# A change to a kernel

A Trainium2 kernel in raw Bass. Each change is traced through the code before it is run; then its result is given, and at the end why.

## The inputs

From the reference program:

~~~python
kernel_name = 'mk_recurrent_d1_jaxref_r8_e7a584'
_drawn_inputs = setup_inputs
def setup_inputs(seed: int=0):
    np.random.seed(seed)
    _w = jnp.asarray
    def _L0_attn_setup():
        import jax, jax.numpy as jnp
        import numpy as np
        DIM = 512
        N_HEADS = 32
        HEAD_DIM = DIM // N_HEADS
        key = jax.random.key(seed)
        k0, k1, k2, k3, k4 = jax.random.split(key, 5)
        B, T = (2, 256)
        x = jax.random.normal(k0, (B, T, DIM), dtype=jnp.float32)
        s = 1.0 / np.sqrt(DIM)
        wq = jax.random.normal(k1, (DIM, DIM), dtype=jnp.float32) * s
        wk = jax.random.normal(k2, (DIM, HEAD_DIM), dtype=jnp.float32) * s
        wv = jax.random.normal(k3, (DIM, HEAD_DIM), dtype=jnp.float32) * s
        wo = jax.random.normal(k4, (DIM, DIM), dtype=jnp.float32) * s
        return {'x': x, 'wq': wq, 'wk': wk, 'wv': wv, 'wo': wo}
    _L0_attn_in = _L0_attn_setup()
    def _L0_ffn_setup():
        import jax, jax.numpy as jnp
        import numpy as np
        THRESHOLD = 3.0
        def _ste_quant_rows(a):
            scale = jnp.max(jnp.abs(a), axis=-1, keepdims=True) / 127.0
            scale = jnp.maximum(scale, 1e-08)
            q = jnp.clip(jnp.round(a / scale), -127.0, 127.0) * scale
            return a + jax.lax.stop_gradient(q - a)
        def _linear8bit(x, W, b):
            col_max = jnp.max(jnp.abs(x), axis=tuple(range(x.ndim - 1)))
            outlier = col_max > THRESHOLD
            x_in = jnp.where(outlier, 0.0, x)
            x_out = jnp.where(outlier, x, 0.0)
            y = _ste_quant_rows(x_in) @ _ste_quant_rows(W).T
            y = y + x_out @ W.T + b
            return y
        key = jax.random.key(seed)
        k1, k2, k3, k4, k5 = jax.random.split(key, 5)
        dim1, dim2 = (512, 2048)
        x = jax.random.normal(k1, (4, 256, dim1), dtype=jnp.float32)
        W1 = jax.random.normal(k2, (dim2, dim1), dtype=jnp.float32) * 0.02
        b1 = jax.random.normal(k3, (dim2,), dtype=jnp.float32) * 0.01
        W2 = jax.random.normal(k4, (dim1, dim2), dtype=jnp.float32) * 0.02
        b2 = jax.random.normal(k5, (dim1,), dtype=jnp.float32) * 0.01
        return {'x': x, 'W1': W1, 'b1': b1, 'W2': W2, 'b2': b2}
    _L0_ffn_in = _L0_ffn_setup()
    _d = {'L0_attn_x': _L0_attn_in['x'], 'L0_attn_wq': _L0_attn_in['wq'], 'L0_attn_wk': _L0_attn_in['wk'], 'L0_attn_wv': _L0_attn_in['wv'], 'L0_attn_wo': _L0_attn_in['wo'], 'L0_ffn_W1': _L0_ffn_in['W1'], 'L0_ffn_b1': _L0_ffn_in['b1'], 'L0_ffn_W2': _L0_ffn_in['W2'], 'L0_ffn_b2': _L0_ffn_in['b2']}
    _x0 = _d['L0_attn_x']
    _d['L0_attn_x'] = jax.random.normal(jax.random.fold_in(jax.random.key(seed), 1), (4, 512, 512), dtype=_x0.dtype)
    del _x0
    return _d
def setup_inputs(seed=0):
    import zlib
    import numpy as np
    out = dict(_drawn_inputs(seed))
    spreads = {}
    factors = {'L0_ffn_b1': 64.0, 'L0_ffn_b2': 62.185}
    for name, (base, spread) in spreads.items():
        noise = np.random.default_rng([zlib.crc32(name.encode()), seed]).standard_normal(out[name].shape)
        drawn = base * np.exp(spread * noise) if base else spread * noise
        out[name] = jnp.asarray(drawn.astype(out[name].dtype))
    for name, factor in factors.items():
        out[name] = (out[name] * factor).astype(out[name].dtype)
    return out
~~~

## The kernel

This version passes the check below. Parts that the changes do not touch are left out, as marked.

~~~python
from contextlib import ExitStack
import concourse.bass as bass
from concourse import mybir
ALU = mybir.AluOpType
ACT = mybir.ActivationFunctionType
AX_X = mybir.AxisListType.X
F32 = mybir.dt.float32
F32R = mybir.dt.float32r
BF16 = mybir.dt.bfloat16
P = 128
BANK = 512
LN_EPS = 1e-5
# ... lines 13 to 17 left out
def block_layernorm_attention_ffn(nc, x, wq, wk, wv, wo, W1, b1, W2, b2, out):
    B, T, D = x.shape
    HD = wk.shape[1]
    H = D // HD
    F = W1.shape[0]
    N = B * T
    KT = D // P
    NT = N // P
    QT = T // P
    FT = F // P
# ... lines 28 to 30 left out
    assert T == BANK and D == BANK and HD == 16 and H * HD == D
    x_rows = x.rearrange("b t d -> (b t) d")
    out_rows = out.rearrange("b t d -> (b t) d")
    xn_d = nc.dram_tensor("xn_scratch", (N, D), F32, kind="Internal").ap()
    xe_d = nc.dram_tensor("xe_scratch", (N, D), F32, kind="Internal").ap()
    so_d = nc.dram_tensor("attn_scratch", (N, D), F32, kind="Internal").ap()
    SPILL = 7
    h_d = nc.dram_tensor("h_scratch", (SPILL, P, N), F32, kind="Internal").ap()
# ... lines 39 to 41 left out
    with ExitStack() as whole:
# ... lines 43 to 47 left out
        ps = whole.enter_context(nc.psum_tensor("ps", [P, 8, BANK], F32))
# ... lines 49 to 51 left out
        b1_col = sb("b1_col", [P, FT])
        big_h = sb("big_h", [P, KT, N], F32R)
        big_l = sb("big_l", [P, KT, N], F32R)
        w1_scale = sb("w1_scale", [P, FT])
# ... lines 56 to 71 left out
        def fill_spare(i):
            spare = slice(6 * HD, P)
# ... lines 74 to 86 left out
        xth = [sp_(f"xth{i}", [P, KT, BANK], F32R) for i in range(2)]
        xtl = [sp_(f"xtl{i}", [P, KT, BANK], F32R) for i in range(2)]
# ... lines 89 to 132 left out
        def stack_queries(sp, u):
            b, f = divmod(u, KT)
            tok = slice(T * b, T * (b + 1))
            for hp in range(NPAIR):
                src = slice(2 * HD * hp, 2 * HD * (hp + 1))
                for n, part in enumerate((big_h, big_l, big_h)):
# ... lines 139 to 150 left out
        a_at = {use: n for n, use in enumerate(a_order)}
        high_at = {use: n for n, use in enumerate(u for u in a_order if u[0] in ("t", "kv", "q"))}
# ... lines 153 to 156 left out
        def tiles_of(part):
            if part < 2:
                return slice(QT // 2 * part, QT // 2 * (part + 1))
            return slice(QT * (part - 1), QT * part)
        def rows_of(g):
            return slice(QT * (g % 2), QT * (g % 2 + 1))
        with nc.Block() as block:
# ... lines 164 to 196 left out
            def _(pool):
# ... lines 198 to 207 left out
                scale = float(HD) ** -0.5
                bands = []
                for p in range(2):
                    bands += [(p, HD * p, HD, scale), (p, 2 * HD + HD * p, HD, scale),
                              (2 + p, 4 * HD + HD * p, HD, scale),
# ... lines 213 to 226 left out
                def steps_along(tile, values):
                    step(nc.gpsimd.memset(tile[:, :], 0.0))
                    for t, v in enumerate(values):
# ... lines 230 to 253 left out
            def _(act):
# ... lines 255 to 258 left out
                def normalize(g):
                    act.wait_ge(s_sh, g + 1)
                    for i in range(QT * g, QT * (g + 1) if g else QT // 2):
                        rows = xa[:, i % (2 * QT), :]
                        nc.scalar.activation(rows, rows, ACT.Identity, bias=shift[:, i:i + 1],
                                             scale=rstd[:, i:i + 1]).then_inc(s_xn, 1)
# ... lines 265 to 303 left out
            def _(dve):
# ... lines 305 to 309 left out
                def layernorm(part):
# ... lines 311 to 324 left out
                    step(nc.vector.tensor_tensor(nt_[:, r], rstd[:, r], rstd[:, r], ALU.mult))
                    step(nc.vector.tensor_tensor(nt_[:, r], nt_[:, r], ve[:, r], ALU.mult))
                    step(nc.vector.tensor_scalar(nt_[:, r], nt_[:, r], -0.5, 1.5, ALU.mult, ALU.add))
                    step(nc.vector.tensor_tensor(rstd[:, r], rstd[:, r], nt_[:, r], ALU.mult))
                    if part != 1:
                        nc.vector.scalar_tensor_tensor(out=shift[:, r], in0=mv[:, r, 0], scalar=-1.0, in1=rstd[:, r],
                                                       op0=ALU.mult, op1=ALU.mult).then_inc(s_sh, 1)
                    else:
                        dve.wait_ge(s_xn, QT // 2)
                        for i in range(QT // 2, QT):
                            nc.vector.tensor_scalar(xa[:, i, :], xa[:, i, :], mv[:, i, 0:1], rstd[:, i:i + 1],
                                                    ALU.subtract, ALU.mult).then_inc(s_xn, 1)
# ... lines 337 to 349 left out
                for kind, g, k in a_order:
                    n = a_at[(kind, g, k)]
                    if kind == "t":
# ... lines 353 to 360 left out
                        if k == KT - 1:
                            if g + 1 < B:
                                layernorm(g + 2)
                            for j in range(KT):
                                nc.vector.tensor_reduce(colmax[:, j, g:g + 1], ps[:, a_at[("t", g, j)] % 8, :], AX_X,
                                                        ALU.max, apply_absolute_value=True).then_inc(s_paf, 1)
                    if kind == "kv":
# ... lines 368 to 373 left out
                        for p in range(2):
                            step(nc.vector.tensor_scalar(km[:, g, p, :], kvh, cols[:, p:p + 1], None,
                                                         ALU.mult))
                            ins = nc.vector.scalar_tensor_tensor(out=km[:, g, p, :], in0=kvl,
                                                                 scalar=cols[:, 2 + p:3 + p],
                                                                 in1=km[:, g, p, :].bitcast(F32),
                                                                 op0=ALU.mult, op1=ALU.add)
# ... lines 381 to 388 left out
                    if kind == "b1":
                        dve.wait_ge(s_pa, n + 1)
                        nc.vector.tensor_copy(b1_col[:, :], ps[:, n % 8, 0:FT]).then_inc(s_paf, 1)
                        dve.wait_ge(s_const, ALL_READY)
                        step(nc.vector.tensor_reduce(colm[:, :], colmax[:, :, :], AX_X, ALU.max))
                        step(nc.vector.tensor_scalar(magc[:, :], colm[:, :], THRESHOLD, MAGIC, ALU.is_le,
                                                     ALU.mult))
                        for c in range(KT):
                            last = nc.vector.tensor_scalar(diag[:, c, :], ident_b[:, :], magc[:, c:c + 1], None,
                                                           ALU.mult)
# ... lines 399 to 406 left out
            def _(pe):
# ... lines 408 to 423 left out
                for kind, g, k in a_order:
# ... lines 425 to 451 left out
                    if kind == "q":
                        c = slice(P * k, P * (k + 1))
# ... lines 454 to 552 left out
        def spread_over(windows):
            return {T0 + CH * w + at: (j, k) for j, (w, steps) in enumerate(windows) for k, at in enumerate(steps)}
# ... lines 555 to 567 left out
        def projected(g, after=0):
# ... lines 569 to 582 left out
        def tail_tile(g, after=0):
# ... lines 584 to 592 left out
        misc_at = {use: n for n, use in enumerate(misc)}
# ... lines 594 to 599 left out
        def group_of(kt):
            return next(n for n, kts in enumerate(GROUPS) if kt in kts)
        with nc.Block() as block:
# ... lines 603 to 609 left out
            def quantize_x(dve, i, part):
                if part == 0:
# ... lines 612 to 614 left out
                    nc.vector.tensor_reduce(xs[:, 0:1], xm[:, :], AX_X, ALU.max,
                                            apply_absolute_value=True).then_inc(s_xst, 1)
                if part == 1:
                    dve.wait_ge(s_xst, 3 * i + 1)
                    nc.vector.tensor_scalar(xs[:, 1:2], xs[:, 0:1], 1.0 / QMAX, SCALE_MIN, ALU.mult,
# ... lines 620 to 623 left out
                if part == 3:
                    dve.wait_ge(s_xst, 3 * i + 3)
                    nc.vector.scalar_tensor_tensor(out=xm[:, :], in0=xi[:, :], scalar=xs[:, 0:1],
                                                   in1=magic_row[:, :], op0=ALU.mult,
# ... lines 628 to 681 left out
            def _(pool):
# ... lines 683 to 685 left out
                for g in range(STEPS):
                    u = unit_at(g, XMASK_AT)
                    if u >= 0:
# ... lines 689 to 691 left out
                        nc.gpsimd.tensor_tensor(xm[:, :], xi[:, :], inlier_row[:, :],
                                                ALU.mult).then_inc(s_xm, 1)
# ... lines 694 to 703 left out
                    if u >= 0:
                        pool.wait_ge(s_d2, 3 * u + 2)
                        for p, t in ((0, ta), (1, tb)):
                            r = rec[:, p, :].rearrange("p (a o) -> p a o", o=1).broadcast_to([P, T // 32, HD])
                            nc.gpsimd.tensor_tensor(ta[:, :, HD * p:HD * (p + 1)], t[:, :, 0:HD], r,
                                                    ALU.mult).then_inc(s_nm, 1)
# ... lines 710 to 768 left out
            def _(dve):
# ... lines 770 to 796 left out
                for g in range(STEPS):
                    if g < CH * U:
# ... lines 799 to 812 left out
                        nc.vector.tensor_reduce(dst, src, AX_X, ALU.max).then_inc(s_red, 1)
# ... lines 814 to 830 left out
                    if unit_at(g, W1_SCALE_AT) == U - 1:
                        dve.wait_ge(s_w1n[0], 16)
                        nc.vector.tensor_reduce(w1_rec[:, 0:1], xi[:, :], AX_X, ALU.max,
                                                apply_absolute_value=True).then_inc(s_w1st, 1)
                        dve.wait_ge(s_w1st, 1)
                        nc.vector.tensor_scalar(w1_scale[:, 0:1], w1_rec[:, 0:1], 1.0 / QMAX, SCALE_MIN, ALU.mult,
                                                ALU.max).then_inc(s_w1st, 1)
                        dve.wait_ge(s_w1st, 2)
                        nc.vector.reciprocal(w1_rec[:, 1:2], w1_scale[:, 0:1]).then_inc(s_w1st, 1)
                        dve.wait_ge(s_w1st, 3)
                        nc.vector.scalar_tensor_tensor(out=w1t_0[:, :], in0=xi[:, :], scalar=w1_rec[:, 1:2],
                                                       in1=magic_row[:, :], op0=ALU.mult,
                                                       op1=ALU.add).then_inc(s_w1m, 1)
                    if unit_at(g, W2_SCALE_AT) == U - 1:
                        dve.wait_ge(s_w2p, 16)
                        nc.vector.tensor_reduce(cst[:, 2:3], probs[0][:, 0:F], AX_X, ALU.max,
                                                apply_absolute_value=True).then_inc(s_w2st, 1)
                        dve.wait_ge(s_w2st, 1)
                        nc.vector.tensor_scalar(w2_scale[:, 0:1], cst[:, 2:3], 1.0 / QMAX, SCALE_MIN, ALU.mult,
# ... lines 850 to 867 left out
            def _(pe):
                def max_piece(u, c):
# ... lines 870 to 878 left out
                    for qt, own, p0, npar in PIECES[m]:
                        rows = slice(0, P if own else 6 * HD)
                        keys = slice(P * qt, P * qt + P) if own else slice(0, P * qt)
# ... lines 882 to 924 left out
                def project(b, j, k):
# ... lines 926 to 931 left out
                    c = slice(P * j, P * (j + 1))
# ... lines 933 to 963 left out
                            pe.wait_ge(s_red, CH * U)
                        else:
                            pe.wait_ge(s_xlo, i - NMAX + 1)
                        for k in range(KT):
                            last = nc.tensor.transpose(ps[:, MAXB[i % NMAX], P * k:P * (k + 1)],
                                                       tail_rows[:, i % 2, P * k:P * (k + 1)], ident[:, :])
                        last.then_inc(s_tt, 1)
                    if unit_at(g, W1_TURN_AT) == U - 1:
                        pe.wait_ge(s_w1r, 1)
                        pe.wait_ge(s_exp, 2 * NB * U)
                        for k in range(KT):
                            last = nc.tensor.transpose(ps[:, STB[0], P * k:P * (k + 1)], w1t_0[:, P * k:P * (k + 1)],
                                                       ident[:, :])
                        last.then_inc(s_w1t, 1)
        attn_ctx.close()
        ffn = ExitStack()
        sf = sb_in(ffn)
        ON = FT - SPILL
        h_on = sf("h_on", [P, ON, N])
        absmax = sf("absmax", [P, N])
        magic2 = sf("magic2", [P, FT])
        am2 = sf("am2", [P, NT])
        h_scale = sf("h_scale", [P, NT])
        h_rec = sf("h_rec", [P, NT])
        w1n_0 = sf("w1n0", [P, D])
        w2n = sf("w2n", [P, F])
        habs = sf("habs", [P, N])
        one = ExitStack()
        s1 = sb_in(one)
        NC = N // BANK
        w1n = [w1n_0, s1("w1n1", [P, D])]
        w1t = [w1t_0, s1("w1t_second", [P, D])]
        w1h = [w1h_0, s1("w1_high_second", [P, KT, P], F32R)]
        w1l = [w1l_0, s1("w1_low_second", [P, KT, P], F32R)]
        w2e = [s1(f"w2e{i}", [P, D]) for i in range(2)]
        w1x = s1("w1_blocks", [P, D])
        hs = [s1(f"hs{i}", [P, N]) for i in range(2)]
# ... lines 1001 to 1007 stand in the diff
        s_w2ev = sem("w2_turned")
        s_w1k, s_w1x = s_x0[0:2], s_x0[2]
        s_w1u = sem("w1_turned")
        s_w2st_d = [sem(f"w2_stored{i}") for i in range(2)]
        s_hb = sem("h_full")
        s_he = sem("h_evicted")
        s_hst = [sem(f"h_stored{i}") for i in range(2)]
        s_cm = sem("feature_max_step")
        s_c2 = sem("feature_magic_ready")
        s_ab = sem("h_abs_ready")
        s_acc = sem("absmax_step")
        s_t2 = sem("absmax_transposed")
        HB, SQ = 4, 32
        def w2_pieces(f):
            return {0: (f,), 1: (f, f + 1), 2: (f + 1,), 3: ()}[f % KT]
        def late_x(f, c):
            return range(EARLY + 2 * c - 2, EARLY + 2 * c) if f == 0 and c in (1, 2) else ()
        aux = []
        for f in range(FT):
            for c in range(NC):
                aux += [("x", i) for i in late_x(f, c)]
                if c == 2 and f == 0:
                    aux.append(("w1", 1))
        aux_at = {use: n for n, use in enumerate(aux)}
        one.close()
        two = ExitStack()
        s2 = sb_in(two)
        HALF = N // 2
        rec_row, w2_row = w2n, w1n_0
        b2_row = s2("b2_row", [P, D])
        hq = [habs[:, HALF * i:HALF * (i + 1)] for i in range(2)]
        hl_ = [s2(f"hload{i}", [P, HALF]) for i in range(2)]
        w2f = [ob[:, i, :] for i in range(2)]
        yb2 = s2("yb2", [P, 4, D])
        LB = 3
        sob = [s2(f"sob{i}", [P, D]) for i in range(LB)]
        xb = [s2(f"xb{i}", [P, D]) for i in range(LB)]
# ... lines 1045 to 1056 left out
        load_at = {m: n for n, m in enumerate(loads)}
        s_b2 = sem("b2_loaded")
        s_sc = sem("token_scale_step")
        s_bc = sem("broadcast_full")
        s_rr = sem("broadcast_evicted")
        s_rm2 = sem("first_rows_scaled")
# ... lines 1063 to 1088 left out
        REC_BANK = (0, 1, 6, 7)
        def partners(i):
            if i < HT:
                return sob[i % LB][:, :], xb[i % LB][:, :]
            return h_on[:, i - HT, 0:D], h_on[:, i - HT, D:2 * D]
# ... lines 1094 to 1101 left out
        with nc.Block() as block:
            def abs_h(act, f):
# ... lines 1104 to 1106 left out
                nc.scalar.activation(habs[:, :], h_tile(f), ACT.Abs, scale=inl2[:, f:f + 1]).then_inc(s_ab, 1)
            def h_tile(f):
                return hs[f % 2][:, :] if f < SPILL else h_on[:, f - SPILL, :]
            @block.sync
            def _(sp):
# ... lines 1112 to 1149 left out
                for f in range(FT):
# ... lines 1151 to 1162 left out
                    if f < SPILL:
                        sp.wait_ge(s_he, NC * (f + 1))
                        sp.dma_start(h_d[f, :, :], hs[f % 2][:, :]).then_inc(s_hst[f % 2], 16)
                for i in range(2):
                    sp.wait_ge(s_w1k[i], X_LOADED + 16 * (FT - 2) // 2)
                    sp.wait_ge(s_hst[i], 16 * ((SPILL + 1 - i) // 2))
                def keep_w2(m):
                    sp.wait_ge(s_v4, m + 1)
                    for n, part in enumerate((w2h, w2l)):
                        sp.dma_start(w2p_d[m, n, :, :], part[m % RB].bitcast(F32)).then_inc(s_wk[m % 2], 16)
                def bring_w2(m):
                    round_multiplied(sp, m - RB)
                    sp.wait_ge(s_wk[m % 2], 32 * FT // 2)
                    for n, part in enumerate((w2h, w2l)):
                        sp.dma_start(part[m % RB].bitcast(F32), w2p_d[m - FT, n, :, :]).then_inc(s_wb[m % RB], 16)
                def load_h(n):
                    m = loads[n]
                    hf, kk = divmod(m, FT)
                    if n >= 2:
                        sp.wait_ge(s_q1, loads[n - 2])
                    sp.dma_start(hl_[n % 2][:, :], h_d[ORDER[kk], :, HALF * hf:HALF * (hf + 1)]
                                 ).then_inc(s_hl[n % 2], 16)
                def load_last(i):
                    if LB <= i < HT:
                        sp.wait_ge(s_z, i - LB + 1)
                    if i == HT:
                        sp.wait_ge(s_q1, FT + ON - 1)
                    loaded = s_sol[i % LB] if i < HT else s_late[i - HT]
                    so_to, x_to = partners(i)
                    sp.dma_start(so_to, so_d[P * i:P * (i + 1), :]).then_inc(loaded, 16)
                    sp.dma_start(x_to, x_rows[P * i:P * (i + 1), :]).then_inc(loaded, 16)
                def store(i):
                    if i == NT - 1:
                        sp.wait_ge(s_zl, 1)
                    else:
                        sp.wait_ge(s_z, i + 1)
                    sp.dma_start(out_rows[P * i:P * (i + 1), :], yb[i % HT]).then_inc(s_out[i % (HT // 2)], 16)
# ... lines 1200 to 1206 stand in the diff
                sp.dma_start(b2_row[:, :], b2.rearrange("(o n) -> o n", o=1).broadcast_to([P, D])).then_inc(s_b2, 16)
                for i in range(2):
                    sp.wait_ge(s_obs[i], 16 * (NT // 2 - 1))
                for i in range(LB):
                    load_last(i)
                for m in range(M2):
                    if m + 1 in load_at and load_at[m + 1] + 2 < len(loads):
                        load_h(load_at[m + 1] + 2)
                    if 2 <= m < FT - 2:
                        load_w2(m + 2)
                    if m < FT:
                        keep_w2(m)
                    if FT - 2 <= m < M2 - 2:
                        bring_w2(m + 2)
                    i = m - FT - 4
                    if 0 <= i < HT:
                        store(i)
                        if i + LB < HT:
                            load_last(i + LB)
                    if FT + ON <= m:
                        for i in range(HT + (m - FT - ON) * HT // SPILL, HT + (m - FT - ON + 1) * HT // SPILL):
                            load_last(i)
                for i in range(HT, NT):
                    store(i)
                for i in range(HT // 2):
                    sp.wait_ge(s_out[i], 32 * NT // HT)
            @block.gpsimd
            def _(pool):
                nc.gpsimd.memset(absmax[:, :], 0.0).then_inc(s_acc, 1)
                def round_w1(f):
                    pool.wait_ge(s_w1m, f + 1)
                    if f == 1:
                        nc.gpsimd.tensor_tensor(w1t[f % 2][:, :], w1t[f % 2][:, :], magic_row[:, :],
                                                ALU.subtract).then_inc(s_w1r, 1)
                    else:
                        nc.gpsimd.tensor_tensor(w1n[f % 2][:, :].rearrange("p (b k i) -> p k b i", b=HB, k=KT),
                                                w1t[f % 2][:, :].rearrange("p (k b i) -> p k b i", b=HB, k=KT),
# ... lines 1244 to 1258 left out
                def bias(i):
# ... lines 1260 to 1265 left out
                for i in range(HT):
                    bias(i)
                    if i:
                        residual(i - 1)
                for i in range(HT - 1, NT - 1):
                    residual(i)
            @block.scalar
            def _(act):
                def silu(i):
                    act.wait_ge(s_y2, i + 1)
                    nc.scalar.activation(scaled(i), scaled(i), ACT.Silu).then_inc(s_g, 1)
                def high_w2(m):
                    act.wait_ge(s_v2, m + 1)
                    if m >= RB:
                        round_multiplied(act, m - RB)
                        act.wait_ge(s_wk[m % 2], 32 * (m // 2))
                    nc.scalar.copy(w2h[m % RB], w2f[m % 2]).then_inc(s_v3, 1)
                def high_w1(f):
                    if f == 1:
                        n = aux_at[("w1", f)]
                        act.wait_ge(s_aux, n + 1)
                        dst = w1h[f % 2][:, :, :].rearrange("p k f -> p (k f)")
                        rows = ps[:, 4 + n % 4, :]
                    else:
                        act.wait_ge(s_w1x, X_LOADED + 16 * HB * (f - 1))
                        act.wait_ge(s_hb, NC * (f - 1))
                        dst = w1h[f % 2][:, :, :].rearrange("p k (a j) -> p k a j", a=HB)
                        rows = w1t[f % 2][:, :].rearrange("p (a k j) -> p k a j", a=HB, k=KT)
                    nc.scalar.copy(dst, rows).then_inc(s_w1hi, 1)
                def high_x(i):
                    n = aux_at[("x", i)]
                    act.wait_ge(s_aux, n + 1)
                    nc.scalar.copy(big_h[:, :, P * i:P * (i + 1)],
                                   ps[:, 4 + n % 4, :].rearrange("p (k t) -> p k t", k=KT)).then_inc(s_xh, 1)
                for f in range(FT):
                    for c in range(NC):
                        for i in late_x(f, c):
                            high_x(i)
                        act.wait_ge(s_hb, NC * f + c + 1)
                        if c == 0 and f == 1:
                            act.wait_ge(s_obt, 16 * len(TAIL_OUT))
                        if c == 0 and 2 <= f < SPILL:
# ... lines 1308 to 1315 stand in the diff
                            abs_h(act, f - 1)
                        if c == 2 and f == 0:
# ... lines 1318 to 1324 stand in the diff
                            nc.scalar.activation(last_abs[:, t], h_tile(f)[:, t], ACT.Abs).then_inc(s_ab, 1)
# ... lines 1326 to 1331 stand in the diff
                    r = slice(BANK * c, BANK * (c + 1))
# ... lines 1333 to 1340 stand in the diff
                for m in range(M2):
                    if 1 < m < FT:
                        high_w2(m)
                    if m >= FT:
                        round_multiplied(act, m - RB)
                    if m:
                        act.wait_ge(s_q2, m)
                        nc.scalar.copy(hqh[m % RB], hq[m % 2]).then_inc(s_q3, 1)
                    if 0 <= m - FT - 2 < HT:
                        silu(m - FT - 2)
                for i in range(HT, NT):
                    silu(i)
            @block.vector
            def _(dve):
                def scale_w1(f):
                    dve.wait_ge(s_w1n[f % 2], 16 * (f // 2 + 1))
                    nc.vector.tensor_reduce(cst[:, 0:1], w1n[f % 2][:, :], AX_X, ALU.max,
                                            apply_absolute_value=True).then_inc(s_w1st, 1)
                    dve.wait_ge(s_w1st, 3 * f + 1)
                    nc.vector.tensor_scalar(w1_scale[:, f:f + 1], cst[:, 0:1], 1.0 / QMAX, SCALE_MIN, ALU.mult,
                                            ALU.max).then_inc(s_w1st, 1)
                    dve.wait_ge(s_w1st, 3 * f + 2)
                    nc.vector.reciprocal(cst[:, 1:2], w1_scale[:, f:f + 1]).then_inc(s_w1st, 1)
                    dve.wait_ge(s_w1st, 3 * f + 3)
                    if f == 2:
                        dve.wait_ge(s_w1t, 1)
                    if f > 2:
                        dve.wait_ge(s_w1lo, f - 1)
                    nc.vector.scalar_tensor_tensor(out=w1t[f % 2][:, :], in0=w1n[f % 2][:, :], scalar=cst[:, 1:2],
                                                   in1=magic_row[:, :], op0=ALU.mult, op1=ALU.add).then_inc(s_w1m, 1)
                def turn_w1(f):
                    dve.wait_ge(s_w1r, f + 1)
                    if f > 2:
                        dve.wait_ge(s_w1k[(f - 1) % 2], X_LOADED + 16 * ((f - 1) // 2))
                    nc.vector.transpose(w1x[:, :], w1n[f % 2][:, :]).then_inc(s_w1u, 1)
                def turn_w2(q):
                    j, part = divmod(q, KT)
# ... lines 1378 to 1394 left out
                def scale_w2(j):
                    dve.wait_ge(s_w2n, 16 * (j + 1))
                    if j:
                        nc.vector.tensor_reduce(cst[:, 2:3], w2n[:, :], AX_X, ALU.max,
                                                apply_absolute_value=True).then_inc(s_w2st, 1)
                        dve.wait_ge(s_w2st, 3 * j + 1)
                        nc.vector.tensor_scalar(w2_scale[:, j:j + 1], cst[:, 2:3], 1.0 / QMAX, SCALE_MIN, ALU.mult,
# ... lines 1402 to 1405 left out
                    nc.vector.tensor_scalar(w2n[:, :], w2n[:, :], cst[:, 3:4], None, ALU.mult).then_inc(s_w2s, 1)
                def feature_max(f):
                    dve.wait_ge(s_he, NC * (f + 1))
                    nc.vector.tensor_reduce(inl2[:, f:f + 1], h_tile(f), AX_X, ALU.max,
                                            apply_absolute_value=True).then_inc(s_cm, 1)
                    dve.wait_ge(s_cm, f + 1)
                    nc.vector.tensor_scalar(magic2[:, f:f + 1], inl2[:, f:f + 1], THRESHOLD, MAGIC, ALU.is_le,
                                            ALU.mult).then_inc(s_c2, 1)
# ... lines 1414 to 1419 left out
                def token_scales(g):
                    r = slice(QT * g, QT * (g + 1))
                    dve.wait_ge(s_t2, g + 1)
                    nc.vector.tensor_reduce(am2[:, r], ps[:, 4 + g, :].rearrange("p (j f) -> p j f", j=QT), AX_X,
                                            ALU.max).then_inc(s_sc, 1)
                    dve.wait_ge(s_sc, 3 * g + 1)
                    nc.vector.tensor_scalar(h_scale[:, r], am2[:, r], 1.0 / QMAX, SCALE_MIN, ALU.mult,
                                            ALU.max).then_inc(s_sc, 1)
                    dve.wait_ge(s_sc, 3 * g + 2)
                    nc.vector.reciprocal(h_rec[:, r], h_scale[:, r]).then_inc(s_sc, 1)
                def quantize_w2(m):
                    f = ORDER[m % FT]
                    dve.wait_ge(s_w2f[m % 2], 16 * (m // 2 + 1))
                    if m >= 2:
                        dve.wait_ge(s_v4, m - 1)
                    nc.vector.tensor_scalar(w2f[m % 2], w2f[m % 2], magic2[:, f:f + 1],
                                            magic2[:, f:f + 1], ALU.add, ALU.subtract).then_inc(s_v2, 1)
                def scale_h(m):
                    hf, kk = divmod(m, FT)
                    f = ORDER[kk]
                    t = slice(HALF * hf, HALF * (hf + 1))
                    if m in load_at:
                        n = load_at[m]
                        dve.wait_ge(s_hl[n % 2], 16 * (n // 2 + 1))
                        src = hl_[n % 2][:, :]
                    else:
                        src = h_on[:, f - SPILL, t]
                    if m == FT:
                        dve.wait_ge(s_rr, NC + 1)
                    if m == 2:
                        dve.wait_ge(s_r3, NC // 2)
                    if m > 2:
                        dve.wait_ge(s_q4, m - 2)
                    nc.vector.tensor_tensor(hq[m % 2], src, rec_row[:, t], ALU.mult).then_inc(s_q1, 1)
                def round_h(m):
                    f = ORDER[m % FT]
                    dve.wait_ge(s_q1, m)
                    nc.vector.tensor_scalar(hq[m % 2], hq[m % 2], magic2[:, f:f + 1],
                                            magic2[:, f:f + 1], ALU.add, ALU.subtract).then_inc(s_q2, 1)
                def low_w2(m):
                    dve.wait_ge(s_v3, m + 1)
                    nc.vector.tensor_tensor(w2l[m % RB], w2f[m % 2], w2h[m % RB].bitcast(F32),
                                            ALU.subtract).then_inc(s_v4, 1)
                def low_h(m):
                    dve.wait_ge(s_q3, m)
# ... lines 1465 to 1473 stand in the diff
                    nc.vector.tensor_scalar(hq[0][:, r], hq[0][:, r], magic2[:, SPILL:SPILL + 1],
                                            magic2[:, SPILL:SPILL + 1], ALU.add, ALU.subtract).then_inc(s_r1, 1)
                def low_rows(c):
                    dve.wait_ge(s_r2, c + 1)
                    r = slice(BANK * c, BANK * (c + 1))
                    nc.vector.tensor_tensor(hql[0][:, r], hq[0][:, r], hqh[0][:, r].bitcast(F32),
                                            ALU.subtract).then_inc(s_r3, 1)
                def take(i):
                    if i == 0:
                        dve.wait_ge(s_rr, NC + 1)
                    dve.wait_ge(s_sum, i + 1)
                    nc.vector.scalar_tensor_tensor(out=scaled(i), in0=ps[:, i % HT, :],
                                                   scalar=h_scale[:, i:i + 1], in1=w2_row[:, :],
                                                   op0=ALU.mult, op1=ALU.mult).then_inc(s_y1, 1)
                def add_bias(i):
                    dve.wait_ge(s_y1, i + 1)
                    nc.vector.tensor_tensor(scaled(i), scaled(i), b2_row[:, :], ALU.add).then_inc(s_y2, 1)
                def gate(i):
                    dve.wait_ge(s_g, i + 1)
                    if i < HT:
                        dve.wait_ge(s_sol[i % LB], 32 * (i // LB + 1))
                    else:
                        dve.wait_ge(s_late[i - HT], 32)
                        dve.wait_ge(s_out[i % (HT // 2)], 32)
                    nc.vector.tensor_tensor(yb[i % HT], scaled(i), partners(i)[0],
                                            ALU.mult).then_inc(s_gz, 1)
                scale_w1(1)
                for f in range(FT):
                    if f == 0:
                        for i in range(EARLY, NT):
                            low_x(i)
                        scale_w1(2)
                        low_w1(1)
                    if f and f + 2 < FT:
                        scale_w1(f + 2)
                    if f:
                        feature_max(f - 1)
                    if f + 2 < FT:
                        turn_w1(f + 2)
                    if f % KT == 0:
                        scale_w2(f // KT)
                    for q in w2_pieces(f):
                        turn_w2(q)
                    if f:
                        accumulate_max(f - 1)
                f = FT - 1
                def take_last(c):
                    t = slice(BANK * c, BANK * (c + 1))
                    dve.wait_ge(s_ab, f + c + 1)
                    nc.vector.scalar_tensor_tensor(out=absmax[:, t], in0=last_abs[:, t], scalar=inl2[:, f:f + 1],
# ... lines 1524 to 1539 stand in the diff
                                        ALU.is_le).then_inc(s_c2, 1)
                dve.wait_ge(s_c2, 2 * (f + 1))
# ... lines 1542 to 1550 stand in the diff
                low_rows(0)
                round_rows(1)
                take_last(3)
                token_scales(2)
                low_rows(1)
                token_scales(3)
                for m in range(M2):
                    if m + 1 < M2:
                        scale_h(m + 1)
                        if m == 1:
                            low_h(1)
                        round_h(m + 1)
                        if 0 < m < FT - 1:
                            quantize_w2(m + 1)
                    if 1 < m < FT:
                        low_w2(m)
                    if m > 1:
                        low_h(m)
                    if m == FT:
                        for i in range(HT):
                            take(i)
                    if 0 <= m - FT - 3 < HT:
                        gate(m - FT - 3)
                dve.wait_ge(s_b2, 16)
                take(HT)
                add_bias(HT)
                for i in range(HT + 1, NT):
                    take(i)
                    gate(i - 1)
                    add_bias(i)
                gate(NT - 1)
                dve.wait_ge(s_gz, NT)
                nc.vector.tensor_tensor(yb[HT - 1], yb[HT - 1], partners(NT - 1)[1], ALU.add).then_inc(s_zl, 1)
            @block.tensor
            def _(pe):
                def aux_bank(use):
                    n = aux_at[use]
                    if n >= 4:
                        kind, i = aux[n - 4]
                        pe.wait_ge({"x": s_xlo, "w1": s_w1lo}[kind], i + 1)
                    return ps[:, 4 + n % 4, :]
                def transpose_x(i):
                    dst = aux_bank(("x", i))
                    pe.wait_ge(s_xel[i - EARLY], 16)
                    for k in range(KT):
                        last = nc.tensor.transpose(dst[:, P * k:P * (k + 1)], xe[i - EARLY][:, P * k:P * (k + 1)],
                                                   ident[:, :])
                    last.then_inc(s_aux, 1)
                def transpose_w1(f):
                    dst = aux_bank(("w1", f))
                    pe.wait_ge(s_w1r, f + 1)
                    for k in range(KT):
                        last = nc.tensor.transpose(dst[:, P * k:P * (k + 1)], w1t[f % 2][:, P * k:P * (k + 1)],
                                                   ident[:, :])
                    last.then_inc(s_aux, 1)
                def spread(src, bank):
                    for j in range(QT):
                        last = nc.tensor.matmul(ps[:, bank, P * j:P * (j + 1)], src[:, j:j + 1].broadcast_to([P, P]),
                                                ident[:, :], start=True, stop=True)
                    last.then_inc(s_bc, 1)
                for f in range(FT):
                    pe.wait_ge(s_w1lo, f + 1)
                    for c in range(NC):
                        for i in late_x(f, c):
                            transpose_x(i)
                        if c == 2 and f == 0:
                            transpose_w1(1)
                        if f == 0:
                            pe.wait_ge(s_xlo, QT * (c + 1))
                        if f:
                            pe.wait_ge(s_he, NC * (f - 1) + c + 1)
                        t = slice(BANK * c, BANK * (c + 1))
                        dst = ps[:, c, :]
                        for k in range(KT):
                            nc.tensor.matmul(dst, w1h[f % 2][:, k, :], big_h[:, k, t], start=(k == 0), stop=False)
                            nc.tensor.matmul(dst, w1h[f % 2][:, k, :], big_l[:, k, t], start=False, stop=False)
# ... lines 1627 to 1633 stand in the diff
                def transpose_max(c):
                    pe.wait_ge(s_acc, FT + c + 1)
                    for j in range(QT):
                        t = BANK * c + P * j
                        last = nc.tensor.transpose(ps[:, 4 + c, P * j:P * (j + 1)], absmax[:, t:t + P], ident[:, :])
                    last.then_inc(s_t2, 1)
                transpose_max(0)
                transpose_max(1)
                def multiply(m, i):
                    kk = m % FT
                    t = slice(P * i, P * (i + 1))
                    nc.tensor.matmul(ps[:, i, :], hqh[m % RB][:, t], w2h[m % RB], start=(kk == 0), stop=False)
                    nc.tensor.matmul(ps[:, i, :], hqh[m % RB][:, t], w2l[m % RB], start=False, stop=False)
                    return nc.tensor.matmul(ps[:, i, :], hql[m % RB][:, t], w2h[m % RB], start=False,
                                            stop=(kk == FT - 1))
                def ready(m):
                    if m < FT:
                        pe.wait_ge(s_v4, m + 1)
                    else:
                        pe.wait_ge(s_wb[m % RB], 32 * (m // RB - FT // RB + 1))
                    pe.wait_ge(s_q4, m)
                def spread_scales(g):
                    pe.wait_ge(s_sc, 3 * g + 3)
                    spread(h_rec[:, QT * g:QT * (g + 1)], REC_BANK[g])
                pe.wait_ge(s_rr, 1)
                spread_scales(0)
                spread_scales(1)
                transpose_max(2)
                pe.wait_ge(s_v4, 1)
                for i in range(HT):
                    if i % QT == 0:
                        pe.wait_ge(s_r3, i // QT + 1)
                    if i == QT - 1:
                        transpose_max(3)
                    if i == QT:
                        spread_scales(2)
                        spread_scales(3)
                    if i in REC_BANK:
                        pe.wait_ge(s_rr, REC_BANK.index(i) + 2)
# ... lines 1673 to 1701 left out
def kernel(**inputs):
# ... lines 1703 to 1712 left out
    for i, (shape, dtype) in enumerate(_OUTS):
# ... lines 1714 to 1719 left out
~~~

## The check

Each version is built for the chip and then run in the instruction-level simulator with its race detector on. The run must end, and the outputs must be finite and agree with the reference within bounds. A version can fail by a data race, a semaphore race, a deadlock, NaN or inf, wrong values, a read of memory that it has not written, or a refusal by the build. The simulator fills memory that was never written with NaN and refuses most reads of bytes that still belong to an earlier tile. The race detector takes semaphore waits and drains, with what follows from them, as order. Queue order serves between TensorE's matmuls and transposes, except in the row-tile case below; on another engine it does not order a compute instruction's write after an earlier compute instruction's read, whatever the distance. It also counts as data races, when nothing orders them, two engines on one PSUM bank and 32-partition quadrant, reads included; two matmuls from different row tiles of one tiling mode into one bank and quadrant; and two Pool instructions in which different Q7 cores both read or both write the same 16 partitions, the cores being counted from each operand's start partition. A wait on an engine's compute instruction covers its earlier compute instructions. Most reads of SBUF or PSUM bytes last written under another tensor's name are refused, padding included.

## Change 1, to the kernel above

~~~diff
--- before.py
+++ after.py
@@ -1001,7 +1001,9 @@
         xe = [inlier_row[:, :]] + [hs[1][:, D * i:D * (i + 1)] for i in range(3)]
         last_abs = hs[0]
         inl2 = s1("inl2", [P, FT])
-        cmax = s1("cmax", [P, NC])
+        cmax = s1("cmax", [P, NC + 1])
+        LAST_PARTS = [slice(BANK * c, BANK * (c + 1)) for c in range(NC - 1)]
+        LAST_PARTS += [slice(N - BANK, N - BANK // 2), slice(N - BANK // 2, N)]
         s_w2n = sem("w2_loaded")
         s_w2s = sem("w2_scaled")
         s_aux = sem("aux_full")
@@ -1200,7 +1202,7 @@
                 load_w2(2)
                 load_w2(3)
                 sp.wait_ge(s_hb, NC * FT)
-                sp.wait_ge(s_he, NC * FT)
+                sp.wait_ge(s_he, NC * FT + 1)
                 sp.wait_ge(s_acc, FT + NC)
                 load_h(0)
                 load_h(1)
@@ -1308,8 +1310,11 @@
                             act.wait_ge(s_hst[f % 2], 16 * (f // 2))
                             act.wait_ge(s_cm, f - 1)
                             act.wait_ge(s_ab, f - 1)
-                        nc.scalar.activation(h_tile(f)[:, BANK * c:BANK * (c + 1)], ps[:, c, :], ACT.Identity,
-                                             bias=b1_col[:, f:f + 1], scale=w1_scale[:, f:f + 1]).then_inc(s_he, 1)
+                        for t in (LAST_PARTS[NC - 1:] if f == FT - 1 and c == NC - 1
+                                  else [slice(BANK * c, BANK * (c + 1))]):
+                            nc.scalar.activation(h_tile(f)[:, t], ps[:, c, t.start - BANK * c:t.stop - BANK * c],
+                                                 ACT.Identity, bias=b1_col[:, f:f + 1],
+                                                 scale=w1_scale[:, f:f + 1]).then_inc(s_he, 1)
                         if c == 1 and 2 <= f + 1 < FT:
                             high_w1(f + 1)
                         if c == (0 if f == FT - 1 else 1) and f:
@@ -1318,7 +1323,7 @@
                             high_w1(1)
                         if f == FT - 1:
                             t = slice(BANK * c, BANK * (c + 1))
-                            act.wait_ge(s_he, NC * f + c + 1)
+                            act.wait_ge(s_he, NC * f + c + 1 + (c == NC - 1))
                             if c == NC // 2:
                                 high_w2(0)
                                 high_w2(1)
@@ -1326,6 +1331,8 @@
                 act.wait_ge(s_bc, 1)
                 nc.scalar.copy(w2_row[:, :], ps[:, 0, :]).then_inc(s_rr, 1)
                 def copy_rec(g):
+                    if g < NC // 2:
+                        act.wait_ge(s_rm2, g + 1)
                     act.wait_ge(s_bc, g + 2)
                     nc.scalar.copy(rec_row[:, BANK * g:BANK * (g + 1)], ps[:, REC_BANK[g], :]).then_inc(s_rr, 1)
                 def high_rows(c):
@@ -1333,8 +1340,8 @@
                     act.wait_ge(s_r1, c + 1)
                     nc.scalar.copy(hqh[0][:, r], hq[0][:, r]).then_inc(s_r2, 1)
                 copy_rec(0)
+                high_rows(0)
                 copy_rec(1)
-                high_rows(0)
                 high_rows(1)
                 copy_rec(2)
                 copy_rec(3)
@@ -1465,9 +1472,10 @@
                     nc.vector.tensor_tensor(hql[m % RB], hq[m % 2], hqh[m % RB].bitcast(F32),
                                             ALU.subtract).then_inc(s_q4, 1)
                 def scale_rows(c):
-                    dve.wait_ge(s_rr, c + 2)
+                    dve.wait_ge(s_bc, c + 2)
                     r = slice(BANK * c, BANK * (c + 1))
-                    nc.vector.tensor_tensor(hq[0][:, r], h_on[:, 0, r], rec_row[:, r], ALU.mult).then_inc(s_rm2, 1)
+                    nc.vector.tensor_tensor(hq[0][:, r], h_on[:, 0, r], ps[:, REC_BANK[c], :],
+                                            ALU.mult).then_inc(s_rm2, 1)
                 def round_rows(c):
                     dve.wait_ge(s_rm2, c + 1)
                     r = slice(BANK * c, BANK * (c + 1))
@@ -1524,16 +1532,16 @@
                                                    in1=absmax[:, t], op0=ALU.mult, op1=ALU.max).then_inc(s_acc, 1)
                 quantize_w2(0)
                 quantize_w2(1)
-                for c in range(NC):
+                for c, t in enumerate(LAST_PARTS):
                     if c == NC - 1:
                         low_w2(0)
                         low_w2(1)
                     dve.wait_ge(s_he, NC * f + c + 1)
-                    nc.vector.tensor_reduce(cmax[:, c:c + 1], h_tile(f)[:, BANK * c:BANK * (c + 1)], AX_X,
+                    nc.vector.tensor_reduce(cmax[:, c:c + 1], h_tile(f)[:, t], AX_X,
                                             ALU.max, apply_absolute_value=True).then_inc(s_cm, 1)
-                dve.wait_ge(s_cm, f + NC)
+                dve.wait_ge(s_cm, f + NC + 1)
                 nc.vector.tensor_reduce(inl2[:, f:f + 1], cmax[:, :], AX_X, ALU.max).then_inc(s_cm, 1)
-                dve.wait_ge(s_cm, f + NC + 1)
+                dve.wait_ge(s_cm, f + NC + 2)
                 nc.vector.tensor_scalar(magic2[:, f:f + 1], inl2[:, f:f + 1], THRESHOLD, MAGIC, ALU.is_le,
                                         ALU.mult).then_inc(s_c2, 1)
                 nc.vector.tensor_scalar(inl2[:, f:f + 1], inl2[:, f:f + 1], THRESHOLD, None,
@@ -1542,9 +1550,9 @@
                 dve.wait_ge(s_acc, f + 1)
                 take_last(0)
                 take_last(1)
-                take_last(2)
                 token_scales(0)
                 token_scales(1)
+                take_last(2)
                 scale_rows(0)
                 round_rows(0)
                 scale_rows(1)
@@ -1627,7 +1635,7 @@
                             last = nc.tensor.matmul(dst, w1l[f % 2][:, k, :], big_h[:, k, t], start=False,
                                                     stop=(k == KT - 1))
                         last.then_inc(s_hb, 1)
-                pe.wait_ge(s_he, NC * FT)
+                pe.wait_ge(s_he, NC * FT + 1)
                 spread(w2_scale, 0)
                 for kind, i in aux[-4:]:
                     pe.wait_ge({"x": s_xlo, "w1": s_w1lo}[kind], i + 1)
~~~

### Trace

1. The hunks, with KT=4, NT=16, QT=4, FT=16, N=2048, NC=4, f=15 for the last feature tile.
- H1: `cmax` grows to [128,5]; `LAST_PARTS` = 0:512, 512:1024, 1024:1536, 1536:1792, 1792:2048.
- H2: SP waits `s_he` 65 instead of 64.
- H3: ACT evicts bank 3 at f=15, c=3 in two pieces, each incrementing `s_he`.
- H4: ACT's wait before the Abs into `last_abs` gains 1 at c=3.
- H5: `copy_rec(0)` and `copy_rec(1)` wait on `s_rm2`.
- H6: ACT order becomes copy_rec(0), high_rows(0), copy_rec(1), high_rows(1).
- H7: `scale_rows` waits `s_bc` c+2 and reads `ps[:, REC_BANK[c], :]` instead of `rec_row`.
- H8: five `cmax` reduces; `s_cm` waits raised by 1.
- H9: `take_last(2)` moves after `token_scales(1)`.
- H10: PE waits `s_he` 65.

2. `s_he` counts. f=0..14 give 60. At f=15, c=0,1,2 give 61, 62, 63, and the two halves give 64 and 65. Bank 3 slices are 0:256 and 256:512, into `h_on[:, 8, 1536:1792]` and `1792:2048`. ACT's waits before the Abs are 61, 62, 63, 65, so the c=3 Abs sees both halves. SP and PE wait 65, which is reached. Other waits, `NC * (f + 1)` in `feature_max` (f≤14) and the spill (f<7) among them, stay at or below 60 and are unaffected.

3. `cmax` and `s_cm`. DVE waits `s_he` 61..65 for parts 0..4, matching the slices written in step 2. All five columns are written before `cmax[:, :]` is read. `feature_max(0..14)` gives `s_cm` 15; five reduces give 20 = f+NC+1; the final reduce gives 21 = f+NC+2. Both waits match. `low_w2(0/1)` still run once, at c==3, before part 3. The space growth is 4 bytes.

4. New PSUM read in `scale_rows`. `s_bc` counts: `spread(w2_scale, 0)` 1, `spread_scales(0)` 2 (bank 0), `spread_scales(1)` 3 (bank 1). The wait c+2 covers the four matmuls that fill all 512 columns, the increment sitting on the last. The instruction has one PSUM tensor input, fp32, on VectorE; the Trainium skill, PSUM — Partial Sum Buffer, allows at most one such input and forbids two engines on one bank and quadrant at once, reads included. The values equal what `rec_row[:, r]` held as a copy.

5. Can ACT and DVE meet on bank 0 or 1? ACT's `w2_row` copy from bank 0 increments `s_rr` to 1; PE has `pe.wait_ge(s_rr, 1)` before `spread_scales(0)`; DVE waits `s_bc` 2. That read is ordered before DVE's. `copy_rec(0)` waits `s_rm2` 1, set by `scale_rows(0)`; `copy_rec(1)` waits `s_rm2` 2, set by `scale_rows(1)`. Bank 1's earlier ACT read, the f=15 eviction, is behind PE's `s_he` 65. DVE's `token_scales` read banks 4..7, on which ACT's `copy_rec(2/3)` ordering is through `s_sc` and `s_bc`: `spread_scales(2)` waits `s_sc` 9, and `spread_scales(3)` waits 12, before writing banks 6 and 7. Bank 7 is read by `token_scales(3)`, covered by 12. Closed.

6. Can PE overwrite banks 0 and 1 under DVE's read? `multiply(0, 0)` follows `s_r3` 1 and `s_rr` 2; `s_rr` 2 is `copy_rec(0)`, behind `s_rm2` 1. `multiply(0, 1)` follows `s_rr` 3, `copy_rec(1)`, behind `s_rm2` 2. The `s_rr` order on ACT is still w2_row, 0, 1, 2, 3.

7. What left with `dve.wait_ge(s_rr, c + 2)`? It ordered the write of `hq[0][:, r]` = `habs[:, 0:1024]` after ACT's earlier instructions. The last ACT writer of `habs` is `abs_h(act, 14)` at f=15, c=0. `take_last(0)` waits `s_ab` 16; the `abs_h` calls for 0..14 count 15 and the first `last_abs` Abs is 16, so that write is covered. DVE's own read of `habs` in `accumulate_max(14)` (body left out) is followed by `dve.wait_ge(s_acc, f + 1)` = 16: memset 1 plus 15 accumulates. The write-after-read is closed by that line. `h_on[:, 0]` was written at f=7, long covered by `s_he`. ACT's read of it in `abs_h(7)` is a read beside a read.

8. The write of `rec_row` = `w2n` by `copy_rec` now comes later, with more waits, so its earlier ordering holds. Who reads `rec_row[:, 0:1024]` next? `scale_h(1)`, at m=0 of the loop, with `t` = 0:1024. Its printed waits are `s_hl` when loaded, none on `s_rr` (that is at m == FT only). Before the change, `scale_rows(1)` waited `s_rr` 3, which ordered both copies ahead of it. That wait is gone, so the question is whether another DVE wait covers `copy_rec(0)` and `copy_rec(1)`. `low_rows(0)` waits `s_r2` 1, `high_rows(0)`, which ACT issues after `copy_rec(0)`. `low_rows(1)` waits `s_r2` 2, `high_rows(1)`, issued after `copy_rec(1)`. The check states that a wait on an engine's compute instruction covers its earlier compute instructions. `low_rows(1)` precedes the m loop. Both halves are written before `scale_h(1)`.

9. Deadlock. DVE order: take_last 0, 1, token_scales 0, 1, take_last 2, scale_rows(0), round_rows(0), scale_rows(1), low_rows(0), round_rows(1), take_last(3), token_scales(2), low_rows(1), token_scales(3).
- `s_acc`: 17, 18, 19, 20 for c=0..3, order unchanged; `transpose_max(c)` waits 17+c.
- PE: transpose_max(0), (1) need 17, 18, given before `token_scales(0)` waits `s_t2` 1. `spread_scales(0/1)` need `s_rr` 1 and `s_sc` 3, 6. `s_rr` 1 needs ACT past its c=3 Abs and `s_bc` 1, neither of which needs later DVE work; `high_w2(0/1)` need `s_v2` 1, 2, given early.
- `take_last(2)` needs `s_ab` 18, available; `transpose_max(2)` follows `spread_scales(1)` and needs 19, given before `scale_rows(0)`.
- ACT: copy_rec(0) after scale_rows(0); high_rows(0) needs `s_r1` 1 from round_rows(0); copy_rec(1) needs scale_rows(1), which needs only `s_bc` 3; low_rows(0) needs high_rows(0); high_rows(1) needs round_rows(1). No cycle.
- PE i=0 needs `s_r3` 1 and `s_rr` 2, i=1 `s_rr` 3, i=3 `s_acc` 20, i=4 `s_r3` 2 and `s_sc` 9, 12; `token_scales(3)` needs `s_t2` 4 from i=3. All resolve.

10. Moved `take_last(2)` writes `absmax[:, 1024:1536]`; PE's transposes 0 and 1 read columns 0:1024, and transpose 2 waits 19. Its neighbours `token_scales(1)` and `scale_rows(0)` share no bytes with it. `inl2[:, 15]` is covered by `s_c2` 32. The bias `s_rm2` use by Pool, if any, lies in lines left out; its count is unchanged.

11. No fault follows from the printed lines. The riskiest new accesses are DVE's read of banks 0 and 1, kept apart from ACT by `act.wait_ge(s_rm2, g + 1)`, and `scale_h(1)`'s read of `rec_row`, closed by `dve.wait_ge(s_r2, c + 1)` in `low_rows(1)`. The forecast is a pass.

Verdict before the run: it passes the check (chance of passing: 88 in 100).

### Result

The version passed the check. It also gave the right result on a Trainium2 chip.

## Why change 1 passed

A near version failed with a data race:

~~~text
PsumBankConflict: PSUM bank conflict (core 0): Activation READ(ps) and the earlier DVE READ(ps) both use PSUM bank 0, partitions 0-31, and nothing orders them: the earlier instruction is DVE instruction #942 and engine Activation is only synchronized with DVE instructions through #937.
Prior Instruction I-8627 : DVE TensorTensor wait:S[broadcast_full]>=2 out=[dt.float32@habs_set:[[2048, 128], [1, 512]]] in=[dt.float32@h_on_set:[[18432, 128], [1, 512]], dt.float32@ps_set:[[4096, 128], [1, 512]]] op=AluOpType.mult  update:S[first_rows_scaled]++1
[cut]
~~~

From that version to this one:

~~~diff
--- before.py
+++ after.py
@@ -1332,4 +1332,6 @@
                 nc.scalar.copy(w2_row[:, :], ps[:, 0, :]).then_inc(s_rr, 1)
                 def copy_rec(g):
+                    if g < NC // 2:
+                        act.wait_ge(s_rm2, g + 1)
                     act.wait_ge(s_bc, g + 2)
                     nc.scalar.copy(rec_row[:, BANK * g:BANK * (g + 1)], ps[:, REC_BANK[g], :]).then_inc(s_rr, 1)
~~~

The change makes VectorE read PSUM directly: `scale_rows` takes `ps[:, REC_BANK[c], :]`, banks 0 and 1, after `s_bc` reaches c+2. ScalarE's `copy_rec(g)` reads the same bank behind the same `s_bc` value, g+2. The deciding rule is in the Trainium skill, PSUM — Partial Sum Buffer: two engines may not access one bank and 32-partition quadrant at once, and a read against a read counts.

The line that keeps it right is `act.wait_ge(s_rm2, g + 1)` for g = 0, 1, since `scale_rows` increments `s_rm2` on completion. The near version lacks it. Its message names an Activation read of `ps`, bank 0, unordered with I-8627. That instruction waits on `broadcast_full>=2`, writes 512 columns of `habs` from `h_on` and `ps`, and updates `first_rows_scaled`, so it is `scale_rows(0)`. The Activation read's text is cut, but the only lines that differ add a wait inside `copy_rec`, and `copy_rec(0)` is the one that reads bank 0, so it is `copy_rec(0)`. Message and skill page agree.

Before the change no such wait was needed, because `scale_rows` read `rec_row` in SBUF behind `s_rr` c+2. With that wait gone, `scale_h(1)`'s read of `rec_row[:, 0:1024]` is covered by `low_rows(1)` waiting for `s_r2` 2, from `high_rows(1)`, which ScalarE issues after both copies. The near version on a chip: not run.

The trace in hindsight. Step 5 decided it, naming `s_rm2` 1 and 2 as the separation on banks 0 and 1; steps 6 and 8 closed the overwrite and `rec_row`. Step 7 rested on left-out lines: its `s_acc` 16 assumes one increment per `accumulate_max`, whose body is left out, consistent with `dve.wait_ge(s_acc, f + 1)`; the `s_ab` increment of `abs_h` is printed. Step 6 rested on the left-out tail of PE's loop over `i`, where the calls of `multiply` that follow the printed waits are not shown. Step 10 left Pool's use of `s_rm2`, if any, unseen. The pass settles those doubts for the check, and the chip run gave right values.

To carry over. When a change makes a second engine read a PSUM bank directly instead of its SBUF copy, check that a semaphore orders the two readers of that bank, and list what the removed wait on the copy used to cover.
